# A change to a kernel

A Trainium2 kernel in raw Bass. Each change is traced through the code before it is run; then its result is given, and at the end why.

## The inputs

From the reference program:

~~~python
kernel_name = 'mk_macaron_d1_jaxref_r4_470ffd'
_drawn_inputs = setup_inputs
def setup_inputs(seed: int=0):
    np.random.seed(seed)
    _w = jnp.asarray
    def _L0_attn_setup():
        import jax, jax.numpy as jnp
        import numpy as np
        B, T, C, H = (2, 512, 256, 16)
        D = C // H
        key = jax.random.key(seed)
        ks = jax.random.split(key, 5)
        s = 0.02
        return {'x': jax.random.normal(ks[0], (B, T, C), dtype=jnp.float32), 'W_attn': jax.random.normal(ks[1], (C, 3 * C), dtype=jnp.float32) * s, 'b_attn': jax.random.normal(ks[2], (3 * C,), dtype=jnp.float32) * s, 'W_proj': jax.random.normal(ks[3], (C, C), dtype=jnp.float32) * s, 'b_proj': jax.random.normal(ks[4], (C,), dtype=jnp.float32) * s}
    _L0_attn_in = _L0_attn_setup()
    def _L0_ffn_setup():
        import jax, jax.numpy as jnp
        import numpy as np
        N_EMBD = 256
        N_STATE = 1024
        key = jax.random.key(seed)
        k_x, k_w1, k_b1, k_w2, k_b2 = jax.random.split(key, 5)
        x = jax.random.normal(k_x, (4, 512, N_EMBD), dtype=jnp.float32)
        w1 = jax.random.normal(k_w1, (N_EMBD, N_STATE), dtype=jnp.float32) * (1.0 / np.sqrt(N_EMBD))
        b1 = jax.random.normal(k_b1, (N_STATE,), dtype=jnp.float32) * 0.02
        w2 = jax.random.normal(k_w2, (N_STATE, N_EMBD), dtype=jnp.float32) * (1.0 / np.sqrt(N_STATE))
        b2 = jax.random.normal(k_b2, (N_EMBD,), dtype=jnp.float32) * 0.02
        return {'x': x, 'w1': w1, 'b1': b1, 'w2': w2, 'b2': b2}
    _L0_ffn_in = _L0_ffn_setup()
    _d = {'L0_attn_x': _L0_attn_in['x'], 'L0_attn_W_attn': _L0_attn_in['W_attn'], 'L0_attn_b_attn': _L0_attn_in['b_attn'], 'L0_attn_W_proj': _L0_attn_in['W_proj'], 'L0_attn_b_proj': _L0_attn_in['b_proj'], 'L0_ffn_w1': _L0_ffn_in['w1'], 'L0_ffn_b1': _L0_ffn_in['b1'], 'L0_ffn_w2': _L0_ffn_in['w2'], 'L0_ffn_b2': _L0_ffn_in['b2']}
    _x0 = _d['L0_attn_x']
    _d['L0_attn_x'] = jax.random.normal(jax.random.fold_in(jax.random.key(seed), 1), (4, 2048, 256), dtype=_x0.dtype)
    del _x0
    return _d
def setup_inputs(seed=0):
    import zlib
    import numpy as np
    out = dict(_drawn_inputs(seed))
    spreads = {}
    factors = {'L0_attn_W_attn': 4.101,
     'L0_attn_b_attn': 8.0,
     'L0_attn_W_proj': 3.988,
     'L0_attn_b_proj': 3.243,
     'L0_ffn_b1': 5.01,
     'L0_ffn_b2': 3.368}
    for name, (base, spread) in spreads.items():
        noise = np.random.default_rng([zlib.crc32(name.encode()), seed]).standard_normal(out[name].shape)
        drawn = base * np.exp(spread * noise) if base else spread * noise
        out[name] = jnp.asarray(drawn.astype(out[name].dtype))
    for name, factor in factors.items():
        out[name] = (out[name] * factor).astype(out[name].dtype)
    return out
~~~

## The kernel

This version passes the check below.

~~~python
from contextlib import ExitStack
import concourse.bass as bass
from concourse import mybir
F32 = mybir.dt.float32
F32R = mybir.dt.float32r
ACT = mybir.ActivationFunctionType
ALU = mybir.AluOpType
AX = mybir.AxisListType
P = 128
B, T, C = 4, 2048, 256
H, D = 16, 16
F = 1024
EPS = 1e-5
KC = C // P
FT = F // P
NT = T // P
BLK = 512
NB = T // BLK
TPB = BLK // P
HG = 4
NG = H // HG
PAIRS = HG // 2
VW = D + 1
KS = 3 * D
KK = 2 * KS
KM = KK + 2
SCALE = float(D) ** -0.5
NEVER = -3.0e38
RING = 3
UPS = 4
ACCS = TPB
XNS = 4
PSLOTS = 3
QSLOTS = 3
STEPS = [(g, qb) for g in range(NG) for qb in range(NB)]
HOLD = 4
LEAD = 5
def attention_order():
    tiles, ends = [], []
    for s, (g, qb) in enumerate(STEPS):
        ahead = range(2) if s == 0 else [s + 1]
        tiles += [("qk", n) for n in ahead if n < len(STEPS)]
        for i in range(TPB):
            for p in range(PAIRS):
                for c in range(qb + 1):
                    for u in range(2):
                        tiles.append(("max", s, 2 * p + u, i, c))
        tiles.append(("m", s))
        ends.append(len(tiles))
    order, at = [], 0
    def maxima(upto):
        nonlocal at
        while at < min(upto, len(tiles)):
            order.append(tiles[at])
            at += 1
    maxima(ends[0])
    late = []
    n = done = 0
    for s, (g, qb) in enumerate(STEPS):
        kts = TPB * (qb + 1)
        done += qb + 1
        last = len(STEPS) - 1
        goal = (done + LEAD) * len(tiles) // sum(qb + 1 for _, qb in STEPS)
        goal = min(max(goal, ends[min(s + 1, last)] + 8), ends[min(s + QSLOTS - 1, last)])
        start = at
        for kt in range(kts):
            share = start + (goal - start) * (kt + 1) // kts
            if kt < HOLD:
                share = max(min(share, ends[min(s + 1, last)]), at)
            order.append(("score", s, kt, 0))
            maxima(at + (share - at) // 3)
            order.append(("score", s, kt, 1))
            maxima(at + (share - at) // 2)
            if kt:
                order.append(("pv", s, kt - 1))
            maxima(share)
            n += 1
            while late and late[0][0] <= n:
                order.append(late.pop(0)[1])
        order.append(("pv", s, kts - 1))
        late += [(n + 1, ("yt", s)), (n + 2, ("yc", s))] + [(n + 3, ("out", s, t)) for t in range(TPB)]
    order += [item for _, item in late]
    return order
ORDER = [("v", t) for t in range(NT)] + attention_order()
RING_KINDS = ("v", "qk", "max", "m", "yt", "yc", "out")
RING_NO = {item: n for n, item in enumerate(x for x in ORDER if x[0] in RING_KINDS)}
HI_NO = {item: n for n, item in enumerate(x for x in ORDER if x[0] in ("qk", "m", "yc"))}
SCORE_NO = {item[1:]: n for n, item in enumerate(x for x in ORDER if x[0] == "score")}
PV_NO = {item[1:]: n for n, item in enumerate(x for x in ORDER if x[0] == "pv")}
DIAG_NO = {k: n for n, k in enumerate(k for k in SCORE_NO if k[1] >= TPB * STEPS[k[0]][1])}
LAST_SCORE = [SCORE_NO[s, TPB * (qb + 1) - 1, 1] for s, (_, qb) in enumerate(STEPS)]
LAST_PV = [PV_NO[s, TPB * (qb + 1) - 1] for s, (_, qb) in enumerate(STEPS)]
RINGS, HIS, SCORES, PVS, DIAGS, NS = map(len, (RING_NO, HI_NO, SCORE_NO, PV_NO, DIAG_NO, STEPS))
TPS = KC * NB
QK_DMAS, M_DMAS = 18, 4
def macaron(nc, x, w_attn, b_attn, w_proj, b_proj, w1, w2, b2, b1_cols, bqk_cols, out):
    ctx = ExitStack()
    with ctx:
        def sb(name, shape, dt=F32):
            return ctx.enter_context(nc.sbuf_tensor(name, shape, dt))
        def sem(name):
            return ctx.enter_context(nc.semaphore(name))
        w1h, w1l = sb("w1h", [P, KC, F], F32R), sb("w1l", [P, KC, F], F32R)
        w2h, w2l = sb("w2h", [P, FT, C], F32R), sb("w2l", [P, FT, C], F32R)
        wqkh, wqkl = sb("wqkh", [P, KC, NG, P], F32R), sb("wqkl", [P, KC, NG, P], F32R)
        wvh, wvl = sb("wvh", [P, KC, C], F32R), sb("wvl", [P, KC, C], F32R)
        wph, wpl = sb("wph", [HG * D, NG, C], F32R), sb("wpl", [HG * D, NG, C], F32R)
        b1c = sb("b1c", [P, FT])
        bqk = sb("bqk", [P, NG])
        bvb, bpb, b2b = sb("bvb", [P, C]), sb("bpb", [P, C]), sb("b2b", [P, C])
        ident = sb("ident", [P, P])
        behind = sb("behind", [P, BLK])
        minus_half = sb("minus_half", [P, NT])
        xs = sb("xs", [P, NT, C])
        stats = sb("stats", [P, NT, 6])
        mv = sb("mv", [P, NT, 2])
        ve, rstd = sb("ve", [P, NT]), sb("rstd", [P, NT])
        xth, xtl = sb("xth", [P, KC, T], F32R), sb("xtl", [P, KC, T], F32R)
        wide = sb("wide", [P, 3072])
        pw = wide[:, :].rearrange("p (s u n) -> p s u n", s=PSLOTS, u=2)
        gel = wide[:, 0:2048].rearrange("p (s n) -> p s n", s=UPS)
        xn = wide[:, 2048:3072].rearrange("p (s n) -> p s n", s=XNS)
        qring = sb("qring", [P, QSLOTS, PAIRS, 2, BLK], F32R)
        kbuf = sb("kbuf", [P, 2, PAIRS, T], F32R)
        gsp = kbuf[:, 1].rearrange("p a (s n) -> p (a s) n", n=BLK)
        gh, gl = gsp[:, 0:UPS], gsp[:, UPS:2 * UPS]
        dnh, dnl = sb("dnh", [P, BLK], F32R), sb("dnl", [P, BLK], F32R)
        vall = sb("vall", [P, NT, H, VW])
        part = sb("part", [P, HG * TPB, NB])
        negm = sb("negm", [P, HG * TPB])
        mhl = sb("mhl", [64, BLK], F32R)
        mh, ml = mhl[0:HG, :], mhl[32:32 + HG, :]
        ysb = sb("ysb", [P, BLK])
        rsum = sb("rsum", [P, TPB, HG])
        yn = sb("yn", [P, TPB, HG, D])
        yth, ytl = sb("yth", [HG * D, BLK], F32R), sb("ytl", [HG * D, BLK], F32R)
        def f32(ap):
            return ap.bitcast(F32)
        ring = [ctx.enter_context(nc.psum_tensor(f"ring{i}", [P, BLK], F32)) for i in range(RING)]
        quad = ctx.enter_context(nc.psum_tensor("quad", [P, 4, BLK], F32))
        pvb = ctx.enter_context(nc.psum_tensor("pvb", [P, BLK], F32))
        ups = ring + [pvb]
        s_w = sem("weights_in")
        s_const = sem("constants_set")
        s_split = sem("weights_split")
        s_bias = sem("bias_halved")
        s_x = [sem(f"x_in{i}") for i in range(NB)]
        s_out = sem("block_stored")
        s_stat = sem("stats_done")
        s_aggr = sem("moments_done")
        s_ve = sem("variance_eps")
        s_rstd = sem("rstd_done")
        s_xn = sem("xn_done")
        s_tp = sem("transposed")
        s_xth = sem("xt_high")
        s_xtl = sem("xt_low")
        s_pre = sem("bias_added")
        s_ones = sem("keys_ones_set")
        s_up = sem("hidden_done")
        s_gelu = sem("gelu_done")
        s_gh = sem("gelu_high")
        s_gl = sem("gelu_low")
        s_down = sem("down_done")
        s_res = sem("residual_done")
        s_full = sem("ring_full")
        s_free = sem("ring_free")
        s_hi = sem("high_done")
        s_qk = sem("qk_in")
        s_negm = sem("negm_done")
        s_m = sem("m_in")
        s_sc = sem("scores_done")
        s_exp = sem("exp_done")
        s_mask = sem("masked")
        s_pv = sem("pv_done")
        s_y = sem("y_copied")
        s_rs = sem("sums_inverted")
        WEIGHT_DMAS = 9
        CONSTS = 6
        def wait_apart(engine, sem, count):
            engine.wait_ge(sem, count)
            engine.sem_inc(s_apart[engine.engine], 1)
        s_apart = {e.engine: sem(f"waits_apart_{k}") for k, e in enumerate(
            (nc.sync, nc.gpsimd, nc.vector, nc.scalar, nc.tensor))}
        block = ctx.enter_context(nc.Block())
        @block.sync
        def _(sp):
            st1, st2 = xs[:, 0:8, :], xs[:, 8:16, :]
            sp.dma_start(st1.rearrange("p (k a) c -> p k (a c)", k=KC),
                         w1.rearrange("(k p) f -> p k f", p=P)).then_inc(s_w, 16)
            sp.dma_start(st2, w2.rearrange("(j p) c -> p j c", p=P)).then_inc(s_w, 16)
            sp.dma_start(wide[:, 0:1536].rearrange("p (k c) -> p k c", k=KC),
                         w_attn.rearrange("(k p) c -> p k c", p=P)).then_inc(s_w, 16)
            sp.dma_start(wide[0:HG * D, 1536:2560].rearrange("p (g c) -> p g c", g=NG),
                         w_proj.rearrange("(g p) c -> p g c", g=NG)).then_inc(s_w, 16)
            sp.dma_start(b1c[:, :], b1_cols).then_inc(s_w, 16)
            sp.dma_start(bqk[:, :], bqk_cols).then_inc(s_w, 16)
            sp.dma_start(bvb[:, :], b_attn[2 * C:3 * C].partition_broadcast(P)).then_inc(s_w, 16)
            sp.dma_start(bpb[:, :], b_proj.partition_broadcast(P)).then_inc(s_w, 16)
            sp.dma_start(b2b[:, :], b2.partition_broadcast(P)).then_inc(s_w, 16)
            sp.wait_ge(s_split, 1)
            for i in range(NB):
                sp.dma_start(xs[:, i * TPB:(i + 1) * TPB, :],
                             x[0, i * BLK:(i + 1) * BLK, :].rearrange("(t p) c -> p t c", p=P)).then_inc(s_x[i], 16)
            def send(b):
                for item in ORDER:
                    if item[0] == "qk":
                        n = item[1]
                        g, blk = STEPS[n]
                        wait_apart(sp, s_free, b * RINGS + RING_NO[item] + 1)
                        for p in range(PAIRS):
                            for j, src in enumerate((dnh, dnl, dnh)):
                                sp.dma_start(
                                    f32(kbuf[32 * j:32 * j + 32, g % 2, p, blk * BLK:(blk + 1) * BLK]),
                                    f32(src[64 + 32 * p:96 + 32 * p, :])).then_inc(s_qk, 16)
                        if n >= QSLOTS:
                            wait_apart(sp, s_sc, b * SCORES + LAST_SCORE[n - QSLOTS] + 1)
                        for h in range(HG):
                            p, u = h // 2, h % 2
                            for j, src in enumerate((dnh, dnh, dnl)):
                                r = 32 * j + D * u
                                sp.dma_start(f32(qring[r:r + D, n % QSLOTS, p, u, :]),
                                             f32(src[h * D:(h + 1) * D, :])).then_inc(s_qk, 16)
                with sp.Fori(0, NB) as i:
                    n = (b * 2 + 1) * NB + i
                    wait_apart(sp, s_res, n + 2)
                    sp.dma_start(out[b, bass.ds(i * BLK, BLK), :].rearrange("(t p) c -> p t c", p=P),
                                 xs[:, bass.ds(i * TPB, TPB), :]).then_inc(s_out, 16)
            with sp.Fori(0, B - 1) as b:
                send(b)
                wait_apart(sp, s_out, (b + 1) * (16 * NB))
                for i in range(NB):
                    sp.dma_start(xs[:, i * TPB:(i + 1) * TPB, :],
                                 x[b + 1, i * BLK:(i + 1) * BLK, :].rearrange("(t p) c -> p t c", p=P)
                                 ).then_inc(s_x[i], 16)
            send(B - 1)
            sp.wait_ge(s_out, 16 * B * NB)
        @block.gpsimd
        def _(gp):
            nc.gpsimd.memset(ident[:, :], 0.0).then_inc(s_const, 1)
            nc.gpsimd.memset(behind[:, :], 0.0).then_inc(s_const, 1)
            nc.gpsimd.memset(minus_half[:, :], -0.5).then_inc(s_const, 1)
            nc.gpsimd.memset(vall[:, :, :, D:VW], 1.0).then_inc(s_const, 1)
            gp.wait_ge(s_const, CONSTS - 2)
            nc.gpsimd.affine_select(out=ident[:, :], in_=ident[:, :], compare_op=ALU.not_equal, fill=1.0,
                                    base=0, pattern=[[-1, P]], channel_multiplier=1).then_inc(s_const, 1)
            nc.gpsimd.affine_select(out=behind[:, BLK - P:BLK], in_=behind[:, BLK - P:BLK],
                                    compare_op=ALU.is_ge, fill=NEVER,
                                    base=0, pattern=[[-1, P]], channel_multiplier=1).then_inc(s_const, 1)
            gp.wait_ge(s_w, 16 * WEIGHT_DMAS)
            nc.gpsimd.tensor_scalar(b2b[:, :], b2b[:, :], 0.5, None, ALU.mult).then_inc(s_bias, 1)
            gp.wait_ge(s_bias, 1)
            def inverse_deviation(b, l):
                wait_apart(gp, s_aggr, (b * 3 + (l + 1)) * NT)
                nc.gpsimd.tensor_scalar(ve[:, :], mv[:, :, 1], EPS, None, ALU.add).then_inc(s_ve, 1)
                gp.wait_ge(s_ve, b * 3 + (l + 1))
                nc.gpsimd.tensor_tensor(rstd[:, :], ve[:, :], minus_half[:, :], ALU.pow).then_inc(s_rstd, 1)
            def add_bias(b, l, bias):
                gp.wait_ge(s_xn, (b * 3 + (l + 1)) * NT)
                for t in range(TPB):
                    nc.gpsimd.tensor_tensor(xs[:, t * 4:t * 4 + 4, :], xs[:, t * 4:t * 4 + 4, :],
                                            bias[:, :].unsqueeze(1).broadcast_to([P, 4, C]),
                                            ALU.add).then_inc(s_pre, 1)
            with gp.Fori(0, B) as b:
                inverse_deviation(b, 0)
                add_bias(b, 0, b2b)
                wait_apart(gp, s_res, (b * 2 + 1) * NB + 1)
                wait_apart(gp, s_pre, (b * 3 + 1) * TPB)
                nc.gpsimd.memset(f32(kbuf[KK:P, 1, :, :]), 1.0).then_inc(s_ones, 1)
                wait_apart(gp, s_ones, b + 1)
                inverse_deviation(b, 1)
                add_bias(b, 1, bpb)
                for item in ORDER:
                    if item[0] == "m":
                        wait_apart(gp, s_free, b * RINGS + RING_NO[item] + 1)
                        for h in range(HG):
                            gp.dma_start(f32(qring[KK:KM, item[1] % QSLOTS, h // 2, h % 2, :]),
                                         f32(mhl[h:h + 33:32, :])).then_inc(s_m, 16)
                    elif item[1:] in DIAG_NO and item[0] == "score":
                        key = item[1:]
                        wait_apart(gp, s_exp, b * SCORES + SCORE_NO[key] + 1)
                        tri = pw[:, SCORE_NO[key] % PSLOTS, :, 0:P]
                        nc.gpsimd.affine_select(out=tri, in_=tri, compare_op=ALU.is_ge, fill=0.0, base=0,
                                                pattern=[[0, 2], [1, P]], channel_multiplier=-1).then_inc(s_mask, 1)
                inverse_deviation(b, 2)
                add_bias(b, 2, b2b)
        @block.vector
        def _(dve):
            dve.wait_ge(s_w, 16 * WEIGHT_DMAS)
            parts = []
            for hi, lo, src in (
                (w1h[:, :, :], w1l[:, :, :], xs[:, 0:8, :].rearrange("p (k a) c -> p k (a c)", k=KC)),
                (w2h[:, :, :], w2l[:, :, :], xs[:, 8:16, :]),
                (wph[:, :, :], wpl[:, :, :], wide[0:HG * D, 1536:2560].rearrange("p (g c) -> p g c", g=NG)),
                (wvh[:, :, :], wvl[:, :, :], wide[:, 0:1536].rearrange("p (k c) -> p k c", k=KC)[:, :, 2 * C:]),
            ):
                parts.append((hi, lo, src))
            for q in range(2):
                for k in range(KC):
                    src = wide[:, k * 768 + q * C:k * 768 + (q + 1) * C].rearrange("p (g c) -> p g c", g=NG)
                    parts.append((wqkh[:, k, :, 64 * q:64 * q + 64], wqkl[:, k, :, 64 * q:64 * q + 64], src))
            for n, (hi, lo, src) in enumerate(parts):
                nc.vector.tensor_copy(hi, src).then_inc(s_gh, 1)
            dve.wait_ge(s_gh, len(parts))
            for n, (hi, lo, src) in enumerate(parts):
                ins = nc.vector.tensor_tensor(lo, src, f32(hi), ALU.subtract)
                if n < len(parts) - 1:
                    ins.then_inc(s_gl, 1)
                else:
                    ins.then_inc(s_split, 1)
            nc.vector.memset(pvb[:, :], 0.0).then_inc(s_split, 1)
            nc.vector.memset(f32(qring[:, :, :, :, :]), 0.0).then_inc(s_split, 1)
            nc.vector.memset(f32(kbuf[KK:P, 0, :, :]), 1.0).then_inc(s_split, 1)
            GH0, GL0 = len(parts), len(parts) - 1
            nc.vector.memset(part[:, :, :], 0.0).then_inc(s_res, 1)
            def layer_norm(b, l):
                for t in range(NT):
                    if l == 0 and t % TPB == 0:
                        dve.wait_ge(s_x[t // TPB], (b + 1) * 16)
                    if l == 1 and t == 0:
                        dve.wait_ge(s_res, (b * 2 + 1) * NB + 1)
                    if l == 2 and t == 0:
                        dve.wait_ge(s_free, (b + 1) * RINGS)
                    nc.vector.bn_stats(stats[:, t, :], xs[:, t, :]).then_inc(s_stat, 1)
                for t in range(NT):
                    wait_apart(dve, s_stat, (b * 3 + l) * NT + t + 1)
                    nc.vector.bn_aggr(mv[:, t, :], stats[:, t, :]).then_inc(s_aggr, 1)
                dve.wait_ge(s_rstd, b * 3 + l + 1)
                def normalise(blk):
                    for t in range(blk * TPB, (blk + 1) * TPB):
                        if t >= XNS:
                            dve.wait_ge(s_tp, (b * 3 + l) * TPS + KC * ((t - XNS) // TPB + 1))
                        nc.vector.tensor_scalar(xn[:, t % XNS, :], xs[:, t, :], mv[:, t, 0:1], rstd[:, t:t + 1],
                                                ALU.subtract, ALU.mult).then_inc(s_xn, 1)
                normalise(0)
                for blk in range(NB):
                    if blk + 1 < NB:
                        normalise(blk + 1)
                    for k in range(KC):
                        n = blk * KC + k
                        cols = slice(blk * BLK, (blk + 1) * BLK)
                        dve.wait_ge(s_xth, (b * 3 + l) * TPS + n + 1)
                        nc.vector.tensor_tensor(xtl[:, k, cols], ring[n % RING][:, :], f32(xth[:, k, cols]),
                                                ALU.subtract).then_inc(s_xtl, 1)
            def feed_forward(b, f):
                with dve.Fori(0, NB) as i:
                    n = nc.vector.snap((b * 2 + f) * NB + i)
                    for j in range(FT):
                        slot = j % UPS
                        dve.wait_ge(s_gelu, n * FT + UPS + j + 1)
                        dve.wait_ge(s_down, n * FT + j + 1)
                        nc.vector.tensor_copy(gh[:, slot, :], gel[:, slot, :]).then_inc(s_gh, 1)
                        dve.wait_ge(s_gh, n * FT + GH0 + j + 1)
                        nc.vector.tensor_tensor(gl[:, slot, :], gel[:, slot, :], f32(gh[:, slot, :]),
                                                ALU.subtract).then_inc(s_gl, 1)
                    dve.wait_ge(s_down, n * FT + UPS + FT)
                    dve.wait_ge(s_pre, b * 3 * TPB + (2 * f + 1) * TPB)
                    rows = xs[:, bass.ds(i * TPB, TPB), :]
                    nc.vector.scalar_tensor_tensor(rows, quad[:, :, 0:C], 0.5, rows,
                                                   ALU.mult, ALU.add).then_inc(s_res, 1)
            def attention(b):
                for item in ORDER:
                    kind = item[0]
                    if kind not in RING_KINDS:
                        continue
                    r = RING_NO[item]
                    bank = ring[r % RING]
                    done = b * RINGS + r
                    if kind != "max":
                        dve.wait_ge(s_full, done + 1)
                    if kind == "v":
                        t = item[1]
                        nc.vector.tensor_tensor(
                            vall[:, t, :, 0:D], bank[:, 0:C].rearrange("p (h d) -> p h d", h=H),
                            bvb[:, :].rearrange("p (h d) -> p h d", h=H), ALU.add).then_inc(s_free, 1)
                    elif kind == "qk":
                        g, _ = STEPS[item[1]]
                        dve.wait_ge(s_hi, b * HIS + HI_NO[item] + 1)
                        if item[1]:
                            dve.wait_ge(s_qk, (b * NS + item[1]) * QK_DMAS * 16)
                        nc.vector.scalar_tensor_tensor(dnl[:, :], bank[:, :], bqk[:, g:g + 1], f32(dnh[:, :]),
                                                       ALU.add, ALU.subtract).then_inc(s_free, 1)
                    elif kind == "max":
                        _, s, h, i, c = item
                        qb = STEPS[s][1]
                        row = part[:, i * HG + h, c:c + 1]
                        if (h, i, c) == (0, 0, 0) and s:
                            dve.wait_ge(s_negm, b * NS + s)
                        if c < qb:
                            dve.wait_ge(s_full, done + 1)
                            nc.vector.tensor_reduce(row, bank[:, :], axis=AX.X, op=ALU.max).then_inc(s_free, 1)
                        else:
                            w = P * (i + 1)
                            wait_apart(dve, s_full, done + 1)
                            nc.vector.tensor_tensor_reduce(
                                out=bank[:, 0:w], in0=bank[:, 0:w], in1=behind[:, BLK - w:BLK], scale=1.0,
                                scalar=NEVER, op0=ALU.add, op1=ALU.max, accum_out=row).then_inc(s_free, 1)
                        if (h, i, c) == (HG - 1, TPB - 1, qb):
                            dve.wait_ge(s_free, done + 1)
                            if s:
                                dve.wait_ge(s_full, b * RINGS + RING_NO["m", s - 1] + 1)
                            nc.vector.tensor_reduce(negm[:, :], part[:, :, 0:qb + 1], axis=AX.X, op=ALU.max,
                                                    negate=True).then_inc(s_negm, 1)
                    elif kind == "m":
                        dve.wait_ge(s_hi, b * HIS + HI_NO[item] + 1)
                        if item[1]:
                            dve.wait_ge(s_m, (b * NS + item[1]) * M_DMAS * 16)
                        nc.vector.tensor_tensor(ml, bank[0:HG, :], f32(mh),
                                                ALU.subtract).then_inc(s_free, 1)
                    elif kind == "yt":
                        s = item[1]
                        heads = bank[:, :].rearrange("p (t h e) -> p t h e", t=TPB, h=HG)
                        nc.vector.reciprocal(rsum[:, :, :], heads[:, :, :, D]).then_inc(s_rs, 1)
                        dve.wait_ge(s_rs, b * NS + s + 1)
                        nc.vector.tensor_tensor(yn[:, :, :, :], heads[:, :, :, 0:D],
                                                rsum[:, :, :].unsqueeze(3).broadcast_to([P, TPB, HG, D]),
                                                ALU.mult).then_inc(s_free, 1)
                    elif kind == "yc":
                        dve.wait_ge(s_hi, b * HIS + HI_NO[item] + 1)
                        nc.vector.tensor_tensor(ytl[:, :], bank[0:HG * D, :], f32(yth[:, :]),
                                                ALU.subtract).then_inc(s_free, 1)
                    elif kind == "out":
                        _, s, t = item
                        g, qb = STEPS[s]
                        if g:
                            dve.wait_ge(s_free, b * RINGS + RING_NO["out", s - NB, t] + 1)
                        else:
                            dve.wait_ge(s_pre, (b * 3 + 2) * TPB)
                        tile = xs[:, qb * TPB + t, :]
                        nc.vector.tensor_tensor(tile, bank[:, 0:C], tile, ALU.add).then_inc(s_free, 1)
            with dve.Fori(0, B) as b:
                layer_norm(b, 0)
                feed_forward(b, 0)
                layer_norm(b, 1)
                attention(b)
                layer_norm(b, 2)
                feed_forward(b, 1)
        @block.scalar
        def _(act):
            act.wait_ge(s_split, 4)
            act.wait_ge(s_const, CONSTS)
            nc.scalar.activation(ysb[:, 0:1], ident[:, 0:1], ACT.Copy).then_inc(s_gelu, UPS)
            def layer_norm(b, l):
                for n in range(TPS):
                    blk, k = n // KC, n % KC
                    act.wait_ge(s_tp, (b * 3 + l) * TPS + n + 1)
                    nc.scalar.activation(xth[:, k, blk * BLK:(blk + 1) * BLK], ring[n % RING][:, :],
                                         ACT.Copy).then_inc(s_xth, 1)
            def feed_forward(b, f):
                with act.Fori(0, NB) as i:
                    n = nc.scalar.snap((b * 2 + f) * NB + i)
                    for j in range(FT):
                        act.wait_ge(s_up, n * FT + j + 1)
                        act.wait_ge(s_gl, n * FT + GLF + j)
                        nc.scalar.activation(gel[:, j % UPS, :], ups[j % UPS][:, :], ACT.Gelu,
                                             bias=b1c[:, j:j + 1]).then_inc(s_gelu, 1)
            def attention(b):
                for item in ORDER:
                    kind = item[0]
                    if kind in ("qk", "m", "yc"):
                        bank = ring[RING_NO[item] % RING]
                        act.wait_ge(s_full, b * RINGS + RING_NO[item] + 1)
                        if kind == "qk":
                            if item[1]:
                                act.wait_ge(s_qk, (b * NS + item[1]) * QK_DMAS * 16)
                            g, _ = STEPS[item[1]]
                            nc.scalar.activation(dnh[:, :], bank[:, :], ACT.Identity,
                                                 bias=bqk[:, g:g + 1]).then_inc(s_hi, 1)
                        elif kind == "m":
                            if item[1]:
                                act.wait_ge(s_m, (b * NS + item[1]) * M_DMAS * 16)
                            nc.scalar.activation(mh, bank[0:HG, :], ACT.Copy).then_inc(s_hi, 1)
                        else:
                            nc.scalar.activation(yth[:, :], bank[0:HG * D, :], ACT.Copy).then_inc(s_hi, 1)
                    elif kind == "score":
                        _, s, kt, p = item
                        n = SCORE_NO[s, kt, p]
                        w = BLK - max(0, kt - TPB * STEPS[s][1]) * P
                        act.wait_ge(s_sc, b * SCORES + n + 1)
                        if n >= PSLOTS:
                            act.wait_ge(s_pv, b * PVS + (n - PSLOTS) // PAIRS + 1)
                        half = n % 2
                        nc.scalar.activation(pw[:, n % PSLOTS, :, 0:w], quad[:, 2 * half:2 * half + 2, 0:w],
                                             ACT.Exp, scale=SCALE).then_inc(s_exp, 1)
                    elif kind == "pv" and PV_NO[item[1:]] == LAST_PV[item[1]]:
                        s = item[1]
                        act.wait_ge(s_pv, b * PVS + LAST_PV[s] + 1)
                        if s:
                            act.wait_ge(s_full, b * RINGS + RING_NO["yt", s - 1] + 1)
                        nc.scalar.activation(ysb[:, :], pvb[:, :], ACT.Copy).then_inc(s_y, 1)
            GLF = 7 - UPS + 1
            with act.Fori(0, B) as b:
                layer_norm(b, 0)
                feed_forward(b, 0)
                layer_norm(b, 1)
                attention(b)
                layer_norm(b, 2)
                feed_forward(b, 1)
        @block.tensor
        def _(pe):
            def transpose(out_ap, in_ap):
                return nc.tensor.matmul(out_ap, in_ap, ident[:, :], start=True, stop=True, is_transpose=True)
            def product(out_ap, ah, al, bh, bl, start, stop):
                for n, (a, c) in enumerate(((ah, bh), (ah, bl), (al, bh))):
                    last = nc.tensor.matmul(out_ap, a, c, start=start and n == 0, stop=stop and n == 2)
                return last
            pe.wait_ge(s_split, 4)
            pe.wait_ge(s_const, CONSTS)
            transpose(ring[0][:, 0:P], ident[:, :]).then_inc(s_down, UPS)
            def layer_norm(b, l):
                for n in range(TPS):
                    blk, k = n // KC, n % KC
                    if k == 0:
                        pe.wait_ge(s_xn, (b * 3 + l) * NT + (blk + 1) * TPB)
                    if n >= RING:
                        pe.wait_ge(s_xtl, (b * 3 + l) * TPS + n - RING + 1)
                    for t in range(TPB):
                        last = transpose(ring[n % RING][:, t * P:(t + 1) * P],
                                                   xn[:, (blk * TPB + t) % XNS, k * P:(k + 1) * P])
                    last.then_inc(s_tp, 1)
            def feed_forward(b, f):
                wait_apart(pe, s_xtl, (b * 3 + 2 * f + 1) * TPS)
                with pe.Fori(0, NB) as i:
                    n = nc.tensor.snap((b * 2 + f) * NB + i)
                    cols = bass.ds(i * BLK, BLK)
                    def up(j):
                        pe.wait_ge(s_gelu, n * FT + j + 1)
                        rows = slice(j * P, (j + 1) * P)
                        for k in range(KC):
                            last = product(ups[j % UPS][:, :], w1h[:, k, rows], w1l[:, k, rows],
                                           xth[:, k, cols], xtl[:, k, cols], k == 0, k == KC - 1)
                        last.then_inc(s_up, 1)
                    def down(j):
                        pe.wait_ge(s_gl, n * FT + 7 + j + 1)
                        if j == 0:
                            pe.wait_ge(s_res, n + 1)
                        for t in range(TPB):
                            toks = slice(t * P, (t + 1) * P)
                            last = product(quad[:, t, 0:C], gh[:, j % UPS, toks], gl[:, j % UPS, toks],
                                           w2h[:, j, :], w2l[:, j, :], j == 0, j == FT - 1)
                        last.then_inc(s_down, 1)
                    up(0)
                    up(1)
                    for j in range(FT):
                        if j + 2 < FT:
                            up(j + 2)
                        down(j)
            def attention(b):
                for item in ORDER:
                    kind = item[0]
                    if kind in RING_KINDS:
                        r = RING_NO[item]
                        bank = ring[r % RING]
                        after = {"yc": ("yt", *item[1:2]), "out": ("yc", *item[1:2])}.get(kind)
                        need = max(r - RING, RING_NO[after] if after else -1)
                        if need >= 0:
                            if kind == "yc":
                                wait_apart(pe, s_free, b * RINGS + need + 1)
                            else:
                                pe.wait_ge(s_free, b * RINGS + need + 1)
                    if kind == "v":
                        t = item[1]
                        if t == 0:
                            pe.wait_ge(s_xtl, (b * 3 + 2) * TPS)
                        toks = slice(t * P, (t + 1) * P)
                        for k in range(KC):
                            last = product(bank[:, 0:C], xth[:, k, toks], xtl[:, k, toks],
                                           wvh[:, k, :], wvl[:, k, :], k == 0, k == KC - 1)
                        last.then_inc(s_full, 1)
                    elif kind == "qk":
                        g, blk = STEPS[item[1]]
                        cols = slice(blk * BLK, (blk + 1) * BLK)
                        for k in range(KC):
                            last = product(bank[:, :], wqkh[:, k, g, :], wqkl[:, k, g, :],
                                           xth[:, k, cols], xtl[:, k, cols], k == 0, k == KC - 1)
                        last.then_inc(s_full, 1)
                    elif kind == "max":
                        _, s, h, i, c = item
                        g, qb = STEPS[s]
                        p, u = h // 2, h % 2
                        if (h, i, c) == (0, 0, 0):
                            pe.wait_ge(s_qk, (b * NS + s + 1) * QK_DMAS * 16)
                        w = BLK if c < qb else P * (i + 1)
                        nc.tensor.matmul(bank[:, 0:w], qring[0:KK, s % QSLOTS, p, u, i * P:(i + 1) * P],
                                         kbuf[0:KK, g % 2, p, c * BLK:c * BLK + w],
                                         start=True, stop=True).then_inc(s_full, 1)
                    elif kind == "m":
                        wait_apart(pe, s_negm, b * NS + item[1] + 1)
                        for i in range(TPB):
                            last = transpose(bank[0:HG, i * P:(i + 1) * P],
                                                       negm[:, i * HG:(i + 1) * HG])
                        last.then_inc(s_full, 1)
                    elif kind == "score":
                        _, s, kt, p = item
                        g, qb = STEPS[s]
                        n = SCORE_NO[s, kt, p]
                        off = max(0, kt - TPB * qb) * P
                        if kt == 0 and p == 0:
                            pe.wait_ge(s_m, (b * NS + s + 1) * M_DMAS * 16)
                        if (g, qb, kt, p) == (1, 0, 0, 0):
                            pe.wait_ge(s_ones, b + 1)
                        if n >= 2:
                            pe.wait_ge(s_exp, b * SCORES + n - 1)
                        for u in range(2):
                            last = nc.tensor.matmul(quad[:, 2 * (n % 2) + u, 0:BLK - off],
                                                    kbuf[0:KM, g % 2, p, kt * P:(kt + 1) * P],
                                                    qring[0:KM, s % QSLOTS, p, u, off:BLK], start=True, stop=True)
                        last.then_inc(s_sc, 1)
                    elif kind == "pv":
                        _, s, kt = item
                        g, qb = STEPS[s]
                        off = max(0, kt - TPB * qb) * P
                        pe.wait_ge(s_exp, b * SCORES + SCORE_NO[s, kt, 1] + 1)
                        if kt >= TPB * qb:
                            pe.wait_ge(s_mask, b * DIAGS + DIAG_NO[s, kt, 1] + 1)
                        if kt == 0 and s:
                            pe.wait_ge(s_y, b * NS + s)
                        for h in range(HG):
                            p, u = h // 2, h % 2
                            last = nc.tensor.matmul(pvb[32 * h:32 * h + VW, off:BLK], vall[:, kt, HG * g + h, :],
                                                    pw[:, SCORE_NO[s, kt, p] % PSLOTS, u, 0:BLK - off],
                                                    start=kt == 0, stop=kt == TPB * (qb + 1) - 1)
                        last.then_inc(s_pv, 1)
                    elif kind == "yt":
                        pe.wait_ge(s_y, b * NS + item[1] + 1)
                        for t in range(TPB):
                            last = transpose(bank[:, t * P:(t + 1) * P], ysb[:, t * P:(t + 1) * P])
                        last.then_inc(s_full, 1)
                    elif kind == "yc":
                        for t in range(TPB):
                            last = transpose(bank[0:HG * D, t * P:(t + 1) * P],
                                                       yn[:, t, :, :].rearrange("p h d -> p (h d)"))
                        last.then_inc(s_full, 1)
                    elif kind == "out":
                        _, s, t = item
                        g = STEPS[s][0]
                        toks = slice(t * P, (t + 1) * P)
                        product(bank[:, 0:C], yth[:, toks], ytl[:, toks], wph[:, g, :], wpl[:, g, :],
                                True, True).then_inc(s_full, 1)
            with pe.Fori(0, B) as b:
                layer_norm(b, 0)
                feed_forward(b, 0)
                layer_norm(b, 1)
                attention(b)
                layer_norm(b, 2)
                feed_forward(b, 1)
_INS = ["L0_attn_x", "L0_attn_W_attn", "L0_attn_b_attn", "L0_attn_W_proj", "L0_attn_b_proj",
        "L0_ffn_w1", "L0_ffn_w2", "L0_ffn_b2"]
def kernel(**inputs):
    import numpy as _np
    import concourse.bacc as _bacc
    from concourse import mybir as _mybir
    from concourse.bass_utils import run_bass_kernel_spmd as _run
    nc = _bacc.Bacc("TRN2", target_bir_lowering=False, num_devices=1)
    laid = {name: _np.ascontiguousarray(inputs[name]) for name in _INS}
    laid["b1_cols"] = _np.ascontiguousarray(_np.asarray(inputs["L0_ffn_b1"]).reshape(FT, P).T)
    qk = _np.asarray(inputs["L0_attn_b_attn"])[:2 * C].reshape(2, NG, HG * D)
    laid["bqk_cols"] = _np.ascontiguousarray(qk.transpose(0, 2, 1).reshape(P, NG))
    arrays, args = {}, []
    for name, a in laid.items():
        arrays[f"in_{name}"] = a
        args.append(nc.dram_tensor(f"in_{name}", a.shape, _mybir.dt.from_np(a.dtype), kind="ExternalInput").ap())
    args.append(nc.dram_tensor("out_0", (B, T, C), _mybir.dt.float32, kind="ExternalOutput").ap())
    macaron(nc, *args)
    r = _run(nc, [arrays], core_ids=[0])
    return r.results[0]["out_0"]
~~~

## The check

Each version is built for the chip and then run in the instruction-level simulator with its race detector on. The run must end, and the outputs must be finite and agree with the reference within bounds. A version can fail by a data race, a semaphore race, a deadlock, NaN or inf, wrong values, a read of memory that it has not written, or a refusal by the build. The simulator fills memory that was never written with NaN and refuses most reads of bytes that still belong to an earlier tile.

## Change 1, to the kernel above

~~~diff
--- before.py
+++ after.py
@@ -33,8 +33,8 @@
 PSLOTS = 3
 QSLOTS = 3
 STEPS = [(g, qb) for g in range(NG) for qb in range(NB)]
-HOLD = 4
-LEAD = 5
+HOLD = 0
+LEAD = 3
 def attention_order():
     tiles, ends = [], []
     for s, (g, qb) in enumerate(STEPS):
@@ -78,7 +78,7 @@
             while late and late[0][0] <= n:
                 order.append(late.pop(0)[1])
         order.append(("pv", s, kts - 1))
-        late += [(n + 1, ("yt", s)), (n + 2, ("yc", s))] + [(n + 3, ("out", s, t)) for t in range(TPB)]
+        late += [(n + 2, ("yt", s)), (n + 4, ("yc", s))] + [(n + 5 + t, ("out", s, t)) for t in range(TPB)]
     order += [item for _, item in late]
     return order
 ORDER = [("v", t) for t in range(NT)] + attention_order()
~~~

### Trace

1. Hunk 1: `HOLD` 4→0 and `LEAD` 5→3, which move "qk", "max" and "m" items relative to "score"/"pv" (ring banks, `qring`, `kbuf`, `dnh`, `mhl`, `negm`). Hunk 2: "yt" is due at n+2, "yc" at n+4 and "out" at n+5+t (`ysb`, `yn`, `rsum`, `yth`, `ytl`, `xs`, ring banks). No shapes change. The wait counts that go by an item's position are rebuilt from the new ORDER.

2. Positions. Step 0 has 19 tiles. The `ends` run 19, 53, 103, 169, 187, 221, 271, 337, 355, 389, 439, 505, 523, 557, 607, 672. The goal is (done+3)·672//40, clamped. For s=0 it is 67, s=1: max(100, 111)=111, s=2: max(151, 177)=177, s=3: 218, s=4: 235, s=5: 279, s=6: 345, s=7: 386. Later: 403, 447, 513, 554, 571, 615, 672, 672. Each goal reaches ends[s+1] where that exists, so m(s+1) precedes step s+1. None exceeds ends[s+2].

3. `HOLD = 0` makes `if kt < HOLD` never true. Step 0 shares are 31, 43, 55, 67, so qk 3 (tile 53) now falls in step 0, kt 2. Can it overwrite `qring` slot 0 in use? Sync runs `wait_apart(sp, s_sc, b * SCORES + LAST_SCORE[n - QSLOTS] + 1)`, which for n=3 is LAST_SCORE[0]. That wait closes the overwrite.

4. Can that wait block the producer of its own scores? Qk n starts at tile ends[n-2], and the clamp puts it in step n-3 or later. Its `dnh` write waits for qk n-1's DMAs, which need LAST_SCORE[n-4], already earlier on the PE. Maxima of step s+2 need qk s+2, hence LAST_SCORE[s-1], also earlier. No cycle through sync.

5. Can ACT and PE block each other? Exp of (kt,1) waits for `(n - PSLOTS) // PAIRS + 1` pvs, thus pv kt-1, which is issued after a middle batch of maxima. If that batch held "qk" or "m" at ring r and also item r+3, PE would wait for `s_free`, DVE for `s_hi`, and ACT would sit at that exp.

6. Sizes of that batch: step 0 has share steps of 12, split 4, 4, 4. For kt 2 the middle batch is tiles 47–50; m(1)=52 and qk 3=53 come after pv. For kt 3 it is 59–62, all "max". Step 1 adds 44 over 8 kts, so middle batches hold at most 2; kt 6 covers 101–102, with m(2)=102 last. Step 2 adds 66 over 12, step 3 41 over 16, step 4 17 over 4; these patterns recur, and steps 12 to 14 add 17, 44 and 57 over 4, 8 and 12. None has four items, so r+3 is never inside. The cycle does not form.

7. `kbuf`: qk 8 is tile 271, in step 5, and overwrites group 0's slot. Group 0's last score is in step 3. DMA waits for `s_free` of qk 8, which follows its matmul. The Trainium skill states that matmuls complete in program order, so the old reads are over.

8. `m` rows: m(s+2) may land in step s, in the slot of s-1, whose scores precede its transpose on PE. `mh` and `ml` wait for the previous `s_m`, and `negm` waits for `s_full` of m(s-1). The counts of `s_m` and `s_qk` cannot mix, because a source is rewritten only after all earlier DMAs landed.

9. Late queue. Step 0 ends at n=4: yt at 6, yc at 8, outs at 9–12, and step 1 ends at 12. Step 3 ends at 40: yt 42, yc 44, outs 45–48. Step 4 ends at 44; its yt is due at 46 but stands behind the outs in the FIFO, so yt and yc both leave at n=48, and outs at 49–52. Step 5 ends at 52.

10. Does ACT's `ysb` copy wait on a later yt? At the last pv of step 4 it wants yt 3, emitted at 42; at step 5's, yt 4, emitted at 48. Both precede. PE waits for `s_y` before yt and before the next step's first pv, so `ysb` and `pvb` stay guarded.

11. `yn`: yt(s+1) is written after its `s_full`, later than yc(s)'s transposes. `yth`/`ytl` are rewritten after `s_full` of yc(s+1), later than all outs of s. With outs spread among maxima, `need = max(r - RING, ...)` still covers both bank reuse and yc. `xs` accumulation waits for the out of s-NB, earlier in the FIFO.

12. Pool: "m" waits for a free that may need the pv after its batch, and that pv needs only masks issued earlier; a mask waits for an earlier exp. The last late items precede `dve.wait_ge(s_free, (b + 1) * RINGS)`. Sums per tile keep their operands.

13. Nothing found fails. The riskiest new placement is qk 3 during step 0, closed by the LAST_SCORE wait, with the batch sizes of step 6 ruling out the ACT–PE cycle. The forecast is a pass.

Verdict before the run: it passes the check (chance of passing: 93 in 100).

### Result

The version passed the check.

## Why change 1 passed

A near version deadlocked:

~~~text
DeadlockException: Deadlock detected!
simulate(): machine quiescent with 8 timeline(s) still parked — deadlock:
  Core 0: ACT waits for PE, PE waits for DVE, DVE waits for ACT.
  The program has branches, so an instruction said to be still to come may never run.
  Core 0: ACT is stuck at I-6636 (Activation, kernel.py:482): pv_done (Sem134) is 2 and must be >= 3. PE I-9740 (Matmult, kernel.py:619) adds 1 on each pass of its loop, and PE is stuck in that loop at I-9869; 159 more instructions would add to it.
[cut]
~~~

From that version to this one:

~~~diff
--- before.py
+++ after.py
@@ -35,5 +35,5 @@
 STEPS = [(g, qb) for g in range(NG) for qb in range(NB)]
 HOLD = 0
-LEAD = 2
+LEAD = 3
 def attention_order():
     tiles, ends = [], []
@@ -79,5 +79,5 @@
                 order.append(late.pop(0)[1])
         order.append(("pv", s, kts - 1))
-        late += [(n + 1, ("yt", s)), (n + 2, ("yc", s))] + [(n + 3, ("out", s, t)) for t in range(TPB)]
+        late += [(n + 2, ("yt", s)), (n + 4, ("yc", s))] + [(n + 5 + t, ("out", s, t)) for t in range(TPB)]
     order += [item for _, item in late]
     return order
~~~

The fragile place is the middle batch of maxima, between `order.append(("score", s, kt, 1))` and `order.append(("pv", s, kt - 1))`. ACT's exp of (kt,1) waits for pv kt-1. If that batch holds a "qk" at ring number r and also r+3, PE stops in `pe.wait_ge(s_free, ...)`, DVE waits for `s_hi`, and ACT never reaches the "qk".

In the near version, `LEAD = 2` gives 50 for step 0, raised by `ends[1] + 8` to 61. Its shares are 29, 40, 50, 61. At kt 3 the first batch is 50–52 and the middle batch 53–56. Tile 53 is qk 3 and tile 56 is r+3. Exp n=7 needs (7-3)//2+1 = 3 pvs and sees 2, exactly `pv_done (Sem134) is 2 and must be >= 3`. The message gives the engine cycle; the items are likely these, by count.

`LEAD = 3` gives 67 and shares 31, 43, 55, 67. Tile 53 then falls at kt 2 after pv 1, and step 0's middle batches (23–26, 35–38, 47–50, 59–62) hold only "max". Later middle batches have at most two items. The starting kernel was protected by `HOLD = 4`, which capped step 0 at `ends[1]` = 53. The rule comes from the code's waits and `RING = 3`.

On a chip. No chip run of this version is shown, and a pass in the simulator leaves that open.

The trace in hindsight. Steps 5 and 6 decided it: the trace named the ACT–PE–DVE cycle and counted the batches. The goals, `ends` and batch bounds recount correctly. Step 8 is false: "m(s+2) may land in step s". That tile is ends[s+2]-1, and no goal reaches ends[s+2]: 67 against 103, 111 against 169, 177 against 187, 218 against 221, with the same margin of 3 at steps 7 and 11 (386 of 389, 554 of 557). The order on PE that it gives for the slot of s-1 holds all the same, and so do the waits it lists for `mh`, `ml` and `negm`. The result settles the doubts on `qring`, `kbuf` and `ysb` for the simulated run only. No step rested on left-out lines.

To carry over. When a change moves items in a static order shared by in-order engines, list each batch issued between an exp's score and the pv that this exp waits for, and check that none holds both a bank user needing that same ACT engine and the item one ring turn (`RING`) later.
